# A change to a kernel

A Trainium2 kernel in Tile. Each change is traced through the code before it is run; then its result is given, and at the end why.

## The inputs

From the reference program:

~~~python
kernel_name = 'mk_conv_attn_hybrid_d4_conv_nhwc96_1f976d'
~~~

The reference program's inputs, by name, type and shape:

~~~text
x: float32 [4, 64, 64, 96]
L0_conv_in_proj_w: float32 [384, 96]
L0_conv_conv_w: float32 [192, 1, 3, 3]
L0_conv_conv_b: float32 [192]
L0_conv_x_proj_weight: float32 [4, 38, 192]
L0_conv_dt_projs_weight: float32 [4, 192, 6]
L0_conv_dt_projs_bias: float32 [4, 192]
L0_conv_A_logs: float32 [768, 16]
L0_conv_Ds: float32 [768]
L0_conv_out_norm_w: float32 [192]
L0_conv_out_norm_b: float32 [192]
L0_conv_out_proj_w: float32 [96, 192]
L1_conv_in_proj_w: float32 [768, 192]
L1_conv_conv_w: float32 [384, 1, 3, 3]
L1_conv_conv_b: float32 [384]
L1_conv_x_proj_w: float32 [4, 44, 384]
L1_conv_dt_w: float32 [4, 384, 12]
L1_conv_dt_b: float32 [4, 384]
L1_conv_A_logs: float32 [1536, 16]
L1_conv_Ds: float32 [1536]
L1_conv_out_norm_w: float32 [384]
L1_conv_out_norm_b: float32 [384]
L1_conv_out_proj_w: float32 [192, 384]
L2_attn_Wqkv: float32 [96, 288]
L2_attn_bqkv: float32 [288]
L2_attn_Wff: float32 [96, 96]
L2_attn_bff: float32 [96]
L2_ffn_W1: float32 [384, 96]
L2_ffn_b1: float32 [384]
L2_ffn_W2: float32 [96, 384]
L2_ffn_b2: float32 [96]
L3_attn_Wqkv: float32 [96, 288]
L3_attn_bqkv: float32 [288]
L3_attn_Wff: float32 [96, 96]
L3_attn_bff: float32 [96]
L3_ffn_W1: float32 [384, 96]
L3_ffn_b1: float32 [384]
L3_ffn_W2: float32 [96, 384]
L3_ffn_b2: float32 [96]
~~~

## The kernel

This version passes the check below. Parts that the changes do not touch are left out, as marked.

~~~python
from contextlib import ExitStack
from itertools import count
import concourse.bass as bass
import concourse.tile as tile
from concourse import mybir
F32 = mybir.dt.float32
F16 = mybir.dt.float16
F8 = mybir.dt.float8e5
AF = mybir.ActivationFunctionType
ALU = mybir.AluOpType
AX = mybir.AxisListType
PSUM = bass.MemoryType.PSUM
DRAM = bass.MemoryType.DRAM
ET = mybir.EngineType
IN_ORDER = {ET.PE, ET.DVE, ET.Activation, ET.Pool}
NB, HH, WW, CH = 4, 64, 64, 96
LTOK = HH * WW
WF = WW // 2 + 1
NST = 16
# ... lines 20 to 26 stand in the diff
        self.pre = pre
        self.NI, self.PI, self.KI = NI, P // NI, KI
        self.DI = C * self.PI
        self.NR, self.L, self.nat = NR, NR * 64, nat
        self.R, self.M = R, R + 2 * NST
        self.parts = parts
        self.rows = [(sum(rows[:i]), n) for i, n in enumerate(rows)]
        self.segs = [(sum(segs[:i]), n) for i, n in enumerate(segs)]
        self.eps = eps
CFG0 = Cfg("l0", 2, 1, HH, 0, 6, [(0, 32), (32, 64)], [8] * 8, [512] * 8, 1e-5)
CFG1 = Cfg("l1", 1, 2, WF, 1, 12, [(0, WF)], [8, 8, 6, 6, 5], [512, 512, 384, 384, 320], 1e-5)
def spread(flat, n, inner):
    return flat.rearrange("p (r i) -> p i r", i=inner)
class Env:
    def __init__(self, tc, psum, wide=1):
        self.tc, self.nc, self.psum, self.wide = tc, tc.nc, psum, wide
        self.plain = tc.nc.vector if wide > 1 else tc.nc.gpsimd
        self.later, self.queue, self.done = [], [], {None}
        self.key = self.task = self.wants = None
    def defer(self, fn):
        self.later.append(fn)
    def pool(self, name):
        return self.tc.tile_pool(name=name, bufs=1, reuse_waits="tile")
    def add(self, key, task):
        self.queue.append((key, task))
    def flush(self):
        later, self.later = self.later, []
        for fn in later:
            fn()
    def step(self, kind):
        self.flush()
        if self.task is None:
            if not self.queue:
                return False
            self.key, self.task = self.queue.pop(0)
# ... lines 62 to 64 left out
        try:
            self.wants = next(self.task)
        except StopIteration:
            assert not self.later
            self.done.add(self.key)
            self.task = self.wants = None
# ... lines 71 to 74 left out
    def finish(self):
        while self.task is not None or self.queue:
            self.step(self.wants)
def together(tasks, width):
    tasks, active = list(tasks), []
    while tasks or active:
        while tasks and len(active) < width:
            active.append(tasks.pop(0))
        for task in list(active):
            try:
                yield next(task)
            except StopIteration:
                active.remove(task)
class Inputs:
    def __init__(self, blk, sp, xf, chunks, half, nm, w):
        self.blk, self.sp, self.xf, self.half, self.nm, self.w = blk, sp, xf, half, nm, w
        self.todo = [
            (c, r, n) for c in chunks for p0, p1 in blk.cfg.parts for r, n in blk.rows_of(p0, p1, half == 0)
        ]
        self.ahead, self.wi = [], {}
        for _ in range(2):
            self.load()
    def load(self):
        if not self.todo:
            return
        sp, cfg, nc = self.sp, self.blk.cfg, self.blk.nc
        c, r, n = self.todo.pop(0)
        if c not in self.wi:
            t = sp.tile([CH, cfg.KI, 2, cfg.PI], F32, name=f"{cfg.pre}_wi_{self.nm}_{c}", tag=f"wi{self.w}", bufs=2)
            nc.sync.dma_start(out=t, in_=self.blk.w["inw"][:, :, :, c, :])
# ... lines 105 to 109 left out
        self.ahead.append((self.wi[c], x))
    def take(self):
        self.load()
        return self.ahead.pop(0)
class Block:
    def __init__(self, tc, pool, cfg, w, ident, dram):
        self.tc, self.nc, self.cfg, self.dram, self.w = tc, tc.nc, cfg, dram, w
        self.ident = ident
        nc = tc.nc
        def load(name, shape, src=None):
            t = pool.tile(list(shape), F32, name=f"{cfg.pre}_{name}", tag=f"{cfg.pre}{name}")
            nc.sync.dma_start(out=t, in_=w[name] if src is None else src)
            return t
        self.xpw = load("xpw", (P, C, 4, cfg.NI * cfg.M))
        self.dtw = load("dtw", (cfg.NI * cfg.M, 4, C * P))
        self.dtb = load("dtb", (P, C, 4))
        self.conv_b = load("conv_b", (P, C))
        self.lnw = load("lnw", (P, C))
        self.lnb = load("lnb", (P, C))
        self.mean_w = load("mean_w", (P, P))
        self.A = load("alog", (P, C, 4, NST))
        nc.scalar.activation(self.A, self.A, AF.Exp)
        nc.vector.tensor_scalar(self.A, self.A, -1.0, None, ALU.mult)
        self.eps = pool.tile([P, 1], F32, name=cfg.pre + "_eps", tag=cfg.pre + "eps")
        nc.vector.memset(self.eps, cfg.eps)
        self.skip = pool.tile([P, C, P], F32, name=cfg.pre + "_skip", tag=cfg.pre + "skip")
        self.diag = dram.tile([P, C, 9, P], F32, name=cfg.pre + "_diagd", tag=cfg.pre + "diagd")
        with tc.tile_pool(name=cfg.pre + "ini", bufs=1) as ip:
            ds = ip.tile([P, C, 4], F32, name=cfg.pre + "_ds", tag="ds")
            nc.sync.dma_start(out=ds, in_=w["ds"])
            dsum = ip.tile([P, C], F32, name=cfg.pre + "_dsum", tag="dsum")
            nc.vector.tensor_reduce(dsum, ds, AX.X, ALU.add)
            convw = self.convw = pool.tile([P, C, 9], F32, name=cfg.pre + "_convw", tag=cfg.pre + "convw")
            nc.sync.dma_start(out=convw, in_=w["conv_w"])
            for c in range(C):
                nc.vector.tensor_scalar(self.skip[:, c, :], ident, dsum[:, c : c + 1], None, ALU.mult)
                diag = ip.tile([P, 9, P], F32, name=f"{cfg.pre}_diag{c}", tag="diag", bufs=2)
                for t in range(9):
                    nc.vector.tensor_scalar(diag[:, t, :], ident, convw[:, c, t : t + 1], None, ALU.mult)
                nc.sync.dma_start(out=self.diag[:, c], in_=diag)
    def dram_tile(self, name, shape, g, bufs=NB):
        pre = self.cfg.pre
        return self.dram.tile(list(shape), F32, name=f"{pre}_{name}_{g}", tag=f"{pre}{name}", bufs=bufs)
    def in_proj(self, out, wi, half, xin, n):
        cfg = self.cfg
# ... lines 155 to 165 left out
    def rows_of(self, p0, p1, halo):
        cfg = self.cfg
# ... lines 168 to 170 left out
        blocks = [(r, min(8, hi - r)) for r in range(lo, hi, 8)]
        if blocks[-1][1] < 4 and len(blocks) > 1:
# ... lines 173 to 175 left out
            blocks = [(lo + sum(sizes[:i]), s) for i, s in enumerate(sizes)]
# ... lines 177 to 184 left out
    def project(self, E, g, io):
        nc, cfg = self.nc, self.cfg
        NR, xf, W = cfg.NR, io["xf"], min(E.wide, C)
        io["u"] = u = [self.dram_tile(f"u{j}", (P, C, cfg.L), g) for j in range(2)]
        PR = max(b - a for a, b in cfg.parts)
        def chunk(sp, inputs, c, w):
# ... lines 191 to 194 left out
            for p0, p1 in cfg.parts:
# ... lines 196 to 208 left out
                yield from self.visits(E, inputs, self.rows_of(p0, p1, True), 0, nm, to_pad)
# ... lines 210 to 215 left out
                for t in range(9 if vector else 0):
# ... lines 217 to 220 left out
                    if t == 0:
                        yield
                        nc.vector.tensor_scalar(o, v, k, self.conv_b[:, c : c + 1], ALU.mult, ALU.add)
                    else:
                        nc.vector.scalar_tensor_tensor(o, v, k, o, ALU.mult, ALU.add)
                    yield
                for r, n in cfg.rows:
# ... lines 228 to 245 left out
                if W == 1:
# ... lines 247 to 249 left out
                if W == 1:
                    yield from self.flip_part(sp, g, c, p0, p1, uh, u[1 - cfg.nat])
        with E.pool(f"{cfg.pre}pj{g}") as sp:
            if W == 1:
# ... lines 254 to 256 left out
                for c in range(C):
                    yield from chunk(sp, inputs, c, 0)
                return
            yield from together([chunk(sp, Inputs(self, sp, xf, [c], 0, g, c), c, c) for c in range(C)], W)
            nc.scalar.preload_act_table_set(EXP_LN)
    def flip_part(self, sp, g, c, p0, p1, uh, out):
        nc, cfg = self.nc, self.cfg
        pr, PR = p1 - p0, max(b - a for a, b in cfg.parts)
        ut = sp.tile([P, 64, PR], F32, name=f"ut_{cfg.pre}_{g}_{c}_{p0}", tag="h0", bufs=2)
        for w in range(0, 64, 8):
            yield LATE
# ... lines 268 to 274 left out
    def flip(self, E, g, io):
        cfg = self.cfg
        PR = max(b - a for a, b in cfg.parts)
        todo = [(c, p0, p1) for c in range(C) for p0, p1 in cfg.parts]
        with E.pool(f"{cfg.pre}fl{g}") as sp:
            def load(c, p0, p1):
                uh = sp.tile([P, PR * 64], F32, name=f"fl_{cfg.pre}_{g}_{c}_{p0}", tag="fl", bufs=2)
                n = (p1 - p0) * 64
                self.nc.sync.dma_start(out=uh[:, :n], in_=io["u"][cfg.nat][:, c, p0 * 64 : p1 * 64])
                return uh
            nxt = load(*todo[0])
            for _ in range(8):
                yield
            for n, (c, p0, p1) in enumerate(todo):
                uh, nxt = nxt, load(*todo[n + 1]) if n + 1 < len(todo) else None
                yield from self.flip_part(sp, g, c, p0, p1, uh, io["u"][1 - cfg.nat])
        yield
    def gate(self, E, g, io):
        nc, cfg = self.nc, self.cfg
        io["gz"] = gz = self.dram_tile("gz", (P, C, cfg.L), g)
        PR = max(b - a for a, b in cfg.parts)
        with E.pool(f"{cfg.pre}gt{g}") as sp:
            inputs = Inputs(self, sp, io["xf"], range(C), 1, g, 0)
            for _ in range(8):
                yield
            for c in range(C):
                for p0, p1 in cfg.parts:
                    nm, pr = f"{cfg.pre}_{g}_{c}_{p0}", p1 - p0
                    zh = sp.tile([P, PR * 64], F32, name=f"zh_{nm}", tag="h0", bufs=2)
                    def to_z(r, n, pz):
                        nc.scalar.copy(zh[:, (r - p0) * 64 : (r - p0 + n) * 64], pz[:, : n * 64])
                    yield from self.visits(E, inputs, self.rows_of(p0, p1, False), 1, nm, to_z)
                    yield BURST
                    nc.scalar.activation(zh[:, : pr * 64], zh[:, : pr * 64], AF.Silu)
# ... lines 309 to 321 stand in the diff
                yt = sp.tile([P, 2, 2, C * P], F32, name=f"yt_{nm}", tag=f"yt{b % W}", bufs=2)
                nc.sync.dma_start(
                    out=yt[: n * 64, 0], in_=yn[:, r * 64 : (r + n) * 64, :].rearrange("k t c -> t k c")
                )
                for m in range(n):
                    nc.sync.dma_start(out=yt[m * 64 : (m + 1) * 64, 1], in_=yo[r + m])
                ut = sp.tile([P, C, P], F32, name=f"ut_{nm}", tag=f"ut{b % W}", bufs=2)
# ... lines 329 to 336 stand in the diff
                for b, (r, nr) in blocks:
                    n = nr * 64
                    nm = f"{cfg.pre}_{g}_{r}"
                    z = sp.tile([P, C, 512], F32, name=f"zb_{nm}", tag=f"zb{w}")
                    nc.sync.dma_start(out=z[:, :, :n], in_=gz[:, :, r * 64 : r * 64 + n])
                    y = sp.tile([P, C, 512], F32, name=f"yb_{nm}", tag=f"yb{w}")
                    for i in range(0, nr, 2):
                        m = min(2, nr - i) * 64
                        yt, ut = nxt
                        more = next(todo, None)
                        nxt = load(*more) if more else None
# ... lines 348 to 353 left out
                        for c in range(C):
                            for k in range(4):
                                nc.tensor.matmul(
                                    ps[:, c, :m],
                                    yt[:m, k // 2, k % 2, c * P : (c + 1) * P],
                                    self.ident[:m, :m],
# ... lines 360 to 390 left out
                    for c in range(C if W == 1 else 0):
# ... lines 392 to 394 left out
                        nc.vector.tensor_tensor(y[:, c, :n], pz[:, :n], z[:, c, :n], ALU.mult)
                    if W > 1:
                        yield LATE
                    for c in range(C if W > 1 else 0):
                        nc.vector.scalar_tensor_tensor(
                            y[:, c, :n], y[:, c, :n], self.lnb[:, c : c + 1], z[:, c, :n], ALU.add, ALU.mult
                        )
                    yield
# ... lines 403 to 410 stand in the diff
        self.k, self.a, self.S, self.first, self.last = k, a, S, first, last
        self.rev = k >= 2
        self.nm = f"{self.cfg.pre}_{ph.g}_{k}_{a}"
# ... lines 414 to 425 stand in the diff
    nc = tc.nc
    NBK = SM // P
    NQ = NST // 4
    sp = ctx.enter_context(tc.tile_pool(name="scan", bufs=1))
    ps = ctx.enter_context(tc.tile_pool(name="scanps", bufs=1, space=PSUM))
# ... lines 431 to 439 stand in the diff
        z.u = sp.tile([P, C, SM], F32, name=f"us_{z.nm}", tag="us")
        nc.sync.dma_start(out=z.u[:, :, : z.S], in_=z.ph.io["u"][z.k % 2][:, :, z.a : z.a + z.S])
    def prepare(z):
        blk, cfg, k, S, nm = z.blk, z.cfg, z.k, z.S, z.nm
        rows = cfg.NI * cfg.M
        def room():
            return ps.tile([P, 512], F32, name=f"pp_{nm}", tag="pp")
        z.xd = blk.dram_tile("xd", (rows, SM), nm, bufs=4)
        if z.u is None:
# ... lines 449 to 454 left out
        for c in range(C):
            nc.tensor.matmul(px[:rows, :S], blk.xpw[:, c, k, :], u[:, c, :S], start=(c == 0), stop=(c == C - 1))
# ... lines 457 to 459 left out
        nc.scalar.copy(xs[:rows, :S], px[:rows, :S])
        nc.sync.dma_start(out=z.xd[:, :S], in_=xs[:rows, :S])
        yield
        z.delta = sp.tile([P, C, SM], F32, name=f"delta_{nm}", tag="delta", bufs=2)
        for c in range(C):
            pd = room()
            nc.tensor.matmul(pd[:, :S], blk.dtw[:, k, c * P : (c + 1) * P], xs[:rows, :S], start=True, stop=True)
            yield
            yield
            nc.scalar.activation(z.delta[:, c, :S], pd[:, :S], AF.Identity, bias=blk.dtb[:, c, k : k + 1])
# ... lines 470 to 476 left out
        pbv = pb[:, : NBK * rows].rearrange("p (b m) -> p b m", b=NBK)
        for i, (t, n) in enumerate(z.blocks):
            nc.tensor.transpose(pbv[:n, i, :], xs[:rows, t : t + n], ident[:rows, :rows])
        z.bt = sp.tile([P, NBK, rows], F32, name=f"bt_{nm}", tag=f"bt{cfg.pre}", bufs=2)
# ... lines 481 to 489 left out
        if z.after and z.after.ph.needs[z.after.k % 2] in E.done:
            load_u(z.after)
        yield
        z.dut = sp.tile([P, NBK, C, P], F32, name=f"dut_{nm}", tag="dut", bufs=2)
        for c in range(C):
            pt = room().rearrange("p (b d) -> p b d", b=NBK)
            for i, (t, n) in enumerate(z.blocks):
                nc.tensor.transpose(pt[:n, i, :], z.du[:, c, t : t + n], ident)
# ... lines 498 to 500 left out
    def broadcast(z, n, many, what):
        cfg, S = z.cfg, z.S
        NI, PI = cfg.NI, cfg.PI
        t = sp.tile([P, many, SM], F32, name=f"bc{what}_{z.nm}_{n}", tag=f"bc{what}", bufs=2)
        for i in range(NI):
            r = i * cfg.M + cfg.R + what * NST + n
            nc.sync.dma_start(
                out=t[i * PI : (i + 1) * PI, :, :S],
                in_=z.xd[r : r + many, :S].rearrange("(o n) l -> o n l", o=1).to_broadcast([PI, many, S]),
# ... lines 510 to 515 left out
    def make_bx(z, q):
        NI, PI, M, R = z.cfg.NI, z.cfg.PI, z.cfg.M, z.cfg.R
        for j in range(2):
            t = sp.tile([P, NBK, C, P], F32, name=f"bx_{z.nm}_{q}_{j}", tag="bx", bufs=4)
            z.bx[q, j] = t
            for b, (_, n) in enumerate(z.blocks):
                for i in range(NI):
                    m = i * M + R + 4 * q + j
                    ch = slice(i * PI, (i + 1) * PI)
# ... lines 525 to 528 left out
    class Pieces:
        def __init__(self, z, q, halves):
            self.gen, self.halves = make_bx(z, q), halves
            self.left = 2 * z.cfg.NI * len(z.blocks)
        def take(self, skip=False):
# ... lines 534 to 536 left out
            for _ in range(n):
                next(self.gen, None)
    def drain(gen):
        for _ in gen:
            pass
    turn = count()
    def room(st, j):
        return ps.tile([P, 512], F32, name=f"ab_{st.nm}_{j}", tag=f"ab{next(turn) % 3}")
# ... lines 545 to 560 left out
    def front_b(st):
        S = st.z.S
# ... lines 563 to 595 left out
    def multiply(st):
        z = st.z
        m, n = 4 - len(st.kept), 4 * st.q
# ... lines 599 to 605 left out
    def accumulate(st, hc, first=False, last=False):
        z = st.z
        if first:
            z.acc[st.c] = ps.tile([P, 512], F32, name=f"acc_{z.nm}_{st.c}", tag=f"acc{st.c}").rearrange(
                "p (b d) -> p b d", b=NBK
            )
        blocks = list(enumerate(z.blocks))
        for b, (t, m) in blocks[:: -1 if last else 1]:
            nc.tensor.matmul(
                z.acc[st.c][:m, b, :],
                hc[:, t : t + m],
                ident,
                start=(first and b == 0),
# ... lines 619 to 621 left out
    def add_rest(st):
        m = 4 - len(st.kept)
        for j in range(m):
            accumulate(st, st.h[:, j], last=(st.q == NQ - 1 and j == m - 1))
    def add_kept(st, j):
        accumulate(st, st.hk[j], first=(st.q == 0 and j == 0))
    def open_segment(z, before):
        if z.first:
# ... lines 630 to 634 left out
    def close_chunk(st):
        z, c = st.z, st.c
        y = sp.tile([P, NBK, P], F32, name=f"y_{st.nm}", tag="y", bufs=2)
        for lo, hi, n in z.runs:
            nc.scalar.copy(y[:n, lo:hi], z.acc[c][:n, lo:hi])
            t = z.a + lo * P
            nc.sync.dma_start(
                out=z.ph.io["y"][z.k % 2][z.k // 2, t : t + (hi - lo) * n, c * P : (c + 1) * P].rearrange(
# ... lines 643 to 646 left out
    steps = [Step(z, q, c) for z in segs for q in range(NQ) for c in range(C)]
    none = iter(())
    with tc.manual_schedule(engines=IN_ORDER):
        drain(prepare(segs[0]))
        drain(make_bx(segs[0], 0))
        fetch_b(segs[0], 0)
        fetch_c(segs[0], 0)
# ... lines 654 to 658 left out
        before = older = None
        more, pgen, pwants, at, due = Pieces(segs[0], 1, 4), none, None, 0, 0.0
        def prepare_more(kind):
# ... lines 662 to 664 left out
            pwants = next(pgen, LATE)
            return True
        def slot(kind, hold=False):
# ... lines 668 to 672 left out
            due = min(due + st.z.ph.rate / 3, 3.0)
            for _ in range(min(int(due), 1 + (due >= 2.0))):
                due -= E.step(kind)
        def burst():
            if BURST in (pwants, E.wants):
                E.flush()
            if pwants is BURST:
                return prepare_more(BURST)
            if E.wants is BURST:
# ... lines 682 to 684 left out
        for i, st in enumerate(steps):
            z, q, c, S = st.z, st.q, st.c, st.z.S
            nxt = steps[i + 1] if i + 1 < len(steps) else None
            if q == 0 and c == 0:
                after = z.after
                fresh = at == 0 or z.ph is not segs[at - 1].ph
                if fresh:
                    z.ph.io["y"] = [z.blk.dram_tile(f"y{j}", (2, z.cfg.L, C * P), z.ph.g) for j in range(2)]
                open_segment(z, segs[at - 1] if at else None)
                if after:
                    E.require(after.ph.needs[after.k % 2])
                pgen, pwants = prepare(after) if after else none, None
                at += 1
# ... lines 698 to 703 stand in the diff
                elif after:
                    drain(pgen)
                    more = Pieces(after, 0, 4)
                    fetch_b(after, 0)
            if c == 1:
                if q + 1 < NQ:
                    fetch_c(z, q + 1)
                elif after:
                    fetch_c(after, 0)
            if older:
                add_rest(older)
            if before and 3 in before.kept:
# ... lines 716 to 749 left out
            if 3 in st.kept:
                multiply_kept(st, 3)
            more.take(skip=long and c == C - 1)
            slot(LATE)
            older, before = before, st
        multiply(before)
        if 3 in before.kept:
# ... lines 757 to 761 left out
def normalized(E, ins, grp, eps, g, images, out, dram):
    nc = E.nc
    xn = dram.tile([CH, len(images), LTOK], F32, name=f"xn_{g}", tag="xn", bufs=NB)
    out["xf"] = xn
    bufs = 3 if E.wide == 1 else 16
    with E.pool(f"gn{g}") as sp:
        kept = {}
        def load(b, q):
            if E.wide > 1 and (b, q) in kept:
                return kept[b, q]
            x = sp.tile([CH, 512], F32, name=f"gx{int((b, q) in kept)}_{b}_{q}", tag="gx", bufs=bufs)
            nc.sync.dma_start(out=x, in_=ins["xT"][b, :, q * 512 : (q + 1) * 512])
            kept[b, q] = x
            return x
        if E.wide > 1:
            for b in images:
                for q in range(8):
                    load(b, q)
        yield
        for i, b in enumerate(images):
            st = sp.tile([CH, 8, 6], F32, name=f"gst_{b}", tag="gst", bufs=2)
            for q in range(8):
                x = load(b, q)
# ... lines 785 to 796 left out
            nc.vector.scalar_tensor_tensor(dv, dv, dv, mv[:, 1:2], ALU.mult, ALU.add)
# ... lines 798 to 804 left out
            for q in range(8):
                x = load(b, q)
                yield LATE
# ... lines 808 to 810 left out
def out0(images, ins, x0):
    def task(E, blk, sp, wo, y, r, nr, w):
# ... lines 813 to 835 left out
def out1(att, b):
    def task(E, blk, sp, wo, y, r, nr, w):
        nc = E.nc
        a = sp.tile([HH, 8, 2 * CH], F32, name=f"ab_{b}_{r}", tag=f"ab{w}")
        for i0 in range(0, nr, 2):
            m = min(2, nr - i0)
            po = E.psum(f"po1_{b}_{r}_{i0}")[:HH, : 4 * CH].rearrange("p (k c) -> p k c", k=2)
            for i in range(m):
                if i:
                    yield
                for c in range(C):
                    nc.tensor.matmul(
                        po[:, i, :],
                        y[:, c, (i0 + i) * HH : (i0 + i + 1) * HH],
                        wo[:, c, :],
                        start=(c == 0),
                        stop=(c == C - 1),
                    )
            E.defer(lambda i0=i0, m=m, po=po: nc.scalar.copy(a[:, i0 : i0 + m, :], po[:, :m, :]))
            yield
        nc.sync.dma_start(out=att[:, r : r + nr, :], in_=a[:, :nr, :])
    return task
def fourier(E, cst, x, b, dram, out):
    nc = E.nc
    xf = dram.tile([CH, 2, WF * HH], F32, name=f"xf_{b}", tag="xf", bufs=NB)
    out["xf"] = xf
    G = 12
    with E.pool(f"ff{b}") as sp:
        fw = sp.tile([WW, 2, WF], F32, name=f"fw_{b}", tag="fw")
        nc.sync.dma_start(out=fw, in_=cst["fw"])
        fh = sp.tile([2 * HH, 2 * HH], F32, name=f"fh_{b}", tag="fh")
        nc.sync.dma_start(out=fh, in_=cst["fh"])
        z = sp.tile([2 * HH, WF, CH], F32, name=f"z_{b}", tag="z")
        def load(c0):
            t = sp.tile([WW, HH, G], F32, name=f"xw_{b}_{c0}", tag="xw", bufs=2)
            nc.sync.dma_start(out=t, in_=x.rearrange("(h w) c -> w h c", w=WW)[:, :, c0 : c0 + G])
            return t
        nxt = load(0)
        for _ in range(6):
            yield
        for c0 in range(0, CH, G):
            xw, nxt = nxt, load(c0 + G) if c0 + G < CH else None
            pz = E.psum(f"pfz_{b}_{c0}")[:, : G * WF].rearrange("p (c k) -> p c k", c=G)
            for i in range(G):
                for r in range(2):
                    nc.tensor.matmul(
                        pz[r * HH : (r + 1) * HH, i, :], xw[:, :, i], fw[:, r, :], start=True, stop=True
# ... lines 883 to 889 left out
        for k0 in range(0, WF, 4):
            nk = min(4, WF - k0)
# ... lines 892 to 895 left out
            def put(k0=k0, nk=nk, px=px):
                xo = sp.tile([CH, 2, 4, HH], F32, name=f"xo_{b}_{k0}", tag="xo", bufs=2)
                nc.scalar.copy(xo[:, :, :nk, :], px[:CH, :nk].rearrange("p k r h -> p r k h"))
                nc.sync.dma_start(
                    out=xf[:, :, k0 * HH : (k0 + nk) * HH], in_=xo[:, :, :nk, :].rearrange("p r k h -> p r (k h)")
                )
            E.defer(put)
            yield
        yield
def inverse(E, cst, att, x, b, x1):
    nc = E.nc
    G, HC, WP = 32, 16, 64
    W = min(E.wide, CH // G)
    xs, xd = (t.rearrange("(h w) c -> w h c", w=WW) for t in (x, x1))
    with E.pool(f"fi{b}") as sp:
        ih = sp.tile([2 * HH, 2, HH], F32, name=f"ih_{b}", tag="ih")
# ... lines 912 to 914 left out
        def load(c0):
            a = sp.tile([2 * HH, WP, G], F32, name=f"at_{b}_{c0}", tag="at", bufs=max(W, 2))
            nc.gpsimd.memset(a[:, WF:, :], 0.0)
            for r in range(2):
                nc.sync.dma_start(
                    out=a[r * HH : (r + 1) * HH, :WF, :], in_=att[:, :, r * CH + c0 : r * CH + c0 + G]
                )
            return a
        def channels(c0, a, w):
            v = sp.tile([2 * WP, G, HH], F32, name=f"v_{b}_{c0}", tag=f"v{w}")
# ... lines 925 to 935 left out
            for h0 in range(0, HH, 2 * HC):
                xr = sp.tile([2 * WW, HC, G], F32, name=f"xr1_{b}_{c0}_{h0}", tag=f"xr{w}", bufs=2)
                po = E.psum(f"pio_{b}_{c0}_{h0}").rearrange("p (h c) -> p h c", h=HC)
                halves = [
                    (slice(k * WW, (k + 1) * WW), slice(h0 + k * HC, h0 + (k + 1) * HC)) for k in range(2)
# ... lines 941 to 947 left out
                nc.vector.tensor_tensor(xr, xr, po, ALU.add)
                for p, h in halves:
                    nc.sync.dma_start(out=xd[:, h, c0 : c0 + G], in_=xr[p])
        if W > 1:
            loads = [load(c0) for c0 in range(0, CH, G)]
            yield from together([channels(w * G, a, w) for w, a in enumerate(loads)], W)
        else:
            nxt = load(0)
            for _ in range(6):
                yield
            for c0 in range(0, CH, G):
                a, nxt = nxt, load(c0 + G) if c0 + G < CH else None
# ... lines 960 to 966 stand in the diff
        eps = sp.tile([P, 1], F32, name=f"tk_eps_{b}", tag="eps")
        nc.vector.memset(eps, 1e-5)
        mask = sp.tile([CH, CH], F32, name=f"tk_mask_{b}", tag="mask")
        nc.sync.dma_start(out=mask, in_=consts["head_mask"])
        xn = sp.tile([P, NT, A], F32, name=f"xn_{b}", tag="xn")
        if W == 1:
            id16 = sp.tile([P, P], F16, name=f"id16_{b}", tag="id16")
            nc.scalar.copy(id16, ident)
        nc.gpsimd.memset(xn[:, :, CH:A], 1.0)
        def weights(ly):
# ... lines 977 to 1006 stand in the diff
                t0, v = part
                for t in ts:
                    nc.scalar.activation(xn[:, t0 + t, :CH], xn[:, t0 + t, :CH], AF.Copy, scale=v[:, t : t + 1])
            n = NT // Q
            for i in range(n + 2):
                yield LATE
                if 1 <= i <= n:
                    nc.vector.tensor_reduce(parts[i - 1][1], sq, AX.X, ALU.add)
                if i < n:
# ... lines 1016 to 1018 left out
                    parts.append((t0, v))
                    xs, xq = x[:, t0 : t0 + Q, :], xn[:, t0 : t0 + Q, :CH]
                    nc.vector.tensor_reduce(m, xs, AX.X, ALU.add)
                    nc.vector.scalar_tensor_tensor(
                        xq,
                        m.rearrange("p (t o) -> p t o", o=1).to_broadcast([P, Q, CH]),
# ... lines 1025 to 1027 left out
                        ALU.add,
                    )
                if i >= 2:
                    scale(parts[i - 2], range(4, Q))
# ... lines 1032 to 1037 left out
                if i >= 1:
                    v = parts[i - 1][1]
                    nc.scalar.activation(v, v, AF.Ln, bias=eps, scale=1.0 / CH)
                    nc.scalar.activation(v, v, AF.Exp, scale=-0.5)
                    scale(parts[i - 1], range(4))
        def layer_norm(nm, p):
            t0, w = p * Q, p % W
            yield LATE
# ... lines 1046 to 1048 left out
            nc.vector.tensor_reduce(m, xs, AX.X, ALU.add)
            nc.vector.tensor_scalar(m, m, 1.0 / CH, None, ALU.mult)
            nc.vector.tensor_tensor(
                xq, xs, m.rearrange("p (t o) -> p t o", o=1).to_broadcast([P, Q, CH]), ALU.subtract
# ... lines 1053 to 1056 left out
            yield LATE
            nc.vector.tensor_reduce(v, sq, AX.X, ALU.add)
# ... lines 1059 to 1065 left out
        def small(rows, lhs, rhs, name, into):
            pw = E.psum(name)[:rows, : rhs.shape[1]]
            nc.tensor.matmul(pw, lhs, rhs, start=True, stop=True)
            E.defer(lambda: into(pw))
        def attend(nm, g, w, wo):
            pt = E.psum(f"pt_{nm}_{g}")[:A]
            for i in range(4):
                nc.tensor.transpose(pt[:, i * P : (i + 1) * P], xn[:, g * 4 + i, :], ident)
            xt = sp.tile([A, 512], F32, name=f"xt_{nm}_{g}", tag=f"xt{w}", bufs=1 + (W == 1))
# ... lines 1075 to 1077 left out
            for i in range(4):
                nc.tensor.matmul(po[:, i, :], xt[:, i * P : (i + 1) * P], wo, start=True, stop=True)
            xs = x[:, g * 4 : g * 4 + 4, :]
            yield
            E.defer(lambda: nc.vector.tensor_tensor(xs, xs, po, ALU.add))
            yield
        def feed(nm, g, w, q):
            pt = E.psum(f"ptf_{nm}_{g}")[:CH]
            for i in range(4):
                nc.tensor.transpose(pt[:, i * P : (i + 1) * P], xn[:, g * 4 + i, :CH], ident)
            x8 = sp.tile([CH, 512], F8, name=f"x8_{nm}_{g}", tag=f"x8{w}", bufs=1 + (W == 1))
            E.defer(lambda: nc.vector.tensor_copy(x8, pt, saturate=False))
            yield
            h16 = sp.tile([P, 3, 512], F16, name=f"h16_{nm}_{g}", tag=f"h16{w}")
            h8 = sp.tile([P, 3, 512], F8, name=f"h8_{nm}_{g}", tag=f"h8{w}")
            for j in range(3):
                ph = E.psum(f"ph_{nm}_{g}_{j}")
                nc.tensor.matmul(ph, q["w1"][:, j * P : (j + 1) * P], x8, start=True, stop=True)
                E.defer(lambda j=j, ph=ph: nc.scalar.copy(h16[:, j, :], ph))
                if W > 1:
                    yield LATE if j == 2 else None
# ... lines 1099 to 1101 left out
                nc.scalar.activation(h16[:, j, :], h16[:, j, :], AF.Relu, bias=q["b1"][:, j : j + 1])
# ... lines 1103 to 1105 left out
                E.defer(lambda j=j, pr=pr: nc.vector.tensor_copy(h8[:, j, :], pr, saturate=False))
                yield
            if W > 1:
                for j in range(3):
                    nc.vector.tensor_scalar(
                        h16[:, j, :], h16[:, j, :], q["b1"][:, j : j + 1], 0.0, ALU.add, ALU.max
                    )
                nc.vector.tensor_copy(h8, h16, saturate=False)
            yield
            po = E.psum(f"pfo_{nm}_{g}")[:, : 4 * CH].rearrange("p (t c) -> p t c", t=4)
            for i in range(4):
                for j in range(3):
                    nc.tensor.matmul(
                        po[:, i, :],
                        h8[:, j, i * P : (i + 1) * P],
                        q["w2"][:, j, :],
# ... lines 1122 to 1127 left out
            yield LATE
            E.plain.tensor_tensor(
                y16, y16, q["b2"].rearrange("p (o c) -> p o c", o=1).to_broadcast([P, 4, CH]), ALU.add
            )
            xs = x[:, g * 4 : g * 4 + 4, :]
            E.plain.tensor_tensor(xs, xs, y16, ALU.add)
        def part(ly, p, wo, q):
            nm, w = f"{b}_{ly}", p % W
            groups = range(p * Q // 4, (p + 1) * Q // 4)
            for g in groups:
                yield from attend(nm, g, w, wo)
            yield from layer_norm(nm + "f", p)
            for g in groups:
                yield from feed(nm, g, w, q)
            if ly == 2:
                yield from layer_norm(f"{b}_3a", p)
            else:
                t = slice(p * Q, (p + 1) * Q)
                nc.sync.dma_start(out=out[b].rearrange("(p t) c -> p t c", t=NT)[:, t], in_=x[:, t])
        parts = range(NT // Q)
        if W > 1:
            yield from together([layer_norm(f"{b}_2a", p) for p in parts], W)
# ... lines 1150 to 1157 stand in the diff
                yield from norm_all(nm + "a")
            pg = E.psum(f"pg_{nm}")[:A, :A]
            for t in range(NT):
                nc.tensor.matmul(pg, xn[:, t, :], xn[:, t, :], start=(t == 0), stop=(t == NT - 1))
                if t % 4 == 3:
                    yield
            gs = sp.tile([A, A], F32, name=f"gs_{nm}", tag="gs")
            nc.scalar.copy(gs, pg)
            yield
# ... lines 1167 to 1175 left out
            wo = sp.tile([A, CH], F32, name=f"wo_{nm}", tag="wo")
            small(A, q["wqt"], pw, f"pe_{nm}", lambda t: nc.vector.tensor_tensor(wo, t, q["bff"], ALU.add))
            yield
            if W > 1:
                yield from together([part(ly, p, wo, q) for p in parts], W)
                continue
            for g in range(NT // 4):
                yield from attend(nm, g, 0, wo)
            yield from norm_all(nm + "f")
            for g in range(NT // 4):
                yield from feed(nm, g, 0, q)
        if W == 1:
            nc.sync.dma_start(out=out[b].rearrange("(p t) c -> p t c", t=NT), in_=x)
        yield
def build(tc, ins, consts, out):
    nc = tc.nc
    with ExitStack() as ctx:
        cp = ctx.enter_context(tc.tile_pool(name="const", bufs=1))
        dram = ctx.enter_context(tc.tile_pool(name="dram", bufs=1, space=DRAM))
        nc.scalar.preload_act_table_set(EXP_LN)
        ident = cp.tile([P, P], F32, name="ident", tag="ident")
        nc.sync.dma_start(out=ident, in_=consts["ident"])
        grp = cp.tile([CH, CH], F32, name="grp", tag="grp")
        nc.sync.dma_start(out=grp, in_=consts["group"])
        geps = cp.tile([P, 1], F32, name="geps", tag="geps")
        nc.vector.memset(geps, 1e-5)
        pairs = [dict(images=range(2 * g, 2 * g + 2)) for g in range(2)]
        def begin0(E, g):
            io = pairs[g]
            yield from normalized(E, ins, grp, geps, g, io["images"], io, dram)
            yield from blk[0].project(E, g, io)
        def alone(ctx, task, arg):
            ps = ctx.enter_context(tc.tile_pool(name="aloneps", bufs=8, space=PSUM))
            E = Env(tc, lambda name: ps.tile([P, 512], F32, name=name, tag="ps"), wide=4)
            E.add(None, task(E, arg))
            return E
        head = ctx.enter_context(ExitStack())
        begin = alone(head, begin0, 0)
        begin.step(None)
        blk = [
            Block(tc, cp, cfg, {k[3:]: v for k, v in ins.items() if k.startswith(cfg.pre)}, ident, dram)
            for cfg in (CFG0, CFG1)
        ]
# ... lines 1219 to 1224 stand in the diff
            yield from blk[0].gate(E, g, pairs[g])
        def end0(E, g):
            io = pairs[g]
            put = out0(io["images"], ins, x0)
            yield from blk[0].gated(
                E, g, io, lambda E, *a: put(E, blk[0], *a)
            )
            yield
        def begin1(E, b):
            io = single[b]
# ... lines 1235 to 1255 stand in the diff
            [(end1, 1)],
            [(end1, 2)],
        ]
        begin.finish()
        head.close()
# ... lines 1261 to 1268 stand in the diff
def _constants(np):
    n, k = np.arange(WW), np.arange(WF)
    aw = 2 * np.pi * (np.outer(n, k) % WW) / WW
    cw, sw = np.cos(aw), np.sin(aw)
    sw[:, 0] = sw[:, WF - 1] = 0.0
    ah = 2 * np.pi * (np.outer(n, n) % HH) / HH
    ch, sh = np.cos(ah), np.sin(ah)
    rw, rh = 1 / np.sqrt(WW), 1 / np.sqrt(HH)
    fold = np.where((k == 0) | (k == WF - 1), 1.0, 2.0)[:, None]
    g = np.arange(CH)
    c = {
        "ident": np.eye(128),
# ... lines 1281 to 1285 left out
        "iw": np.concatenate([v for m in (cw, -sw) for v in (m.T * fold * rw, np.zeros((WW - WF, WW)))]),
    }
    return {k: np.ascontiguousarray(v, np.float32) for k, v in c.items()}
def _block_inputs(np, cfg, g):
    NI, PI, M, R = cfg.NI, cfg.PI, cfg.M, cfg.R
    def chan(v):
        v = v.reshape((C, PI) + v.shape[1:])
        v = v.transpose((1, 0) + tuple(range(2, v.ndim)))
        return np.concatenate([v] * NI)
    def dirs(v):
        v = v.reshape((4, cfg.DI) + v.shape[1:])
        return chan(v.transpose((1, 0) + tuple(range(2, v.ndim))))
    inw = g["in_proj_w"].reshape(2, C, PI, CH, cfg.KI).transpose(3, 4, 0, 1, 2)
# ... lines 1299 to 1301 left out
    for i in range(NI):
        half = slice(i * PI, (i + 1) * PI)
# ... lines 1304 to 1306 left out
    wo = g["out_proj_w"]
    if cfg.KI == 2:
        wo = wo.reshape(CH, 2, cfg.DI).transpose(1, 0, 2).reshape(2 * CH, cfg.DI)
# ... lines 1310 to 1312 left out
    return {
# ... lines 1314 to 1321 left out
        "wo": chan(wo.T),
# ... lines 1323 to 1326 left out
def kernel(**inputs):
    import numpy as np
    import concourse.bacc as bacc
    from concourse.bass_utils import run_bass_kernel_spmd
    a = {k: np.asarray(v) for k, v in inputs.items()}
    data = {
        "x": a["x"].reshape(NB, LTOK, CH),
        "xT": a["x"].reshape(NB, LTOK, CH).transpose(0, 2, 1),
    }
    for cfg, pre, names in (
        (CFG0, "L0_conv_", ("x_proj_weight", "dt_projs_weight", "dt_projs_bias")),
        (CFG1, "L1_conv_", ("x_proj_w", "dt_w", "dt_b")),
    ):
        g = {k[len(pre) :]: v for k, v in a.items() if k.startswith(pre)}
        g.update({new: g[old] for new, old in zip(("x_proj", "dt_w", "dt_b"), names)})
        data.update({f"{cfg.pre}_{k}": v for k, v in _block_inputs(np, cfg, g).items()})
    for ly in (2, 3):
        at, ff = f"L{ly}_attn_", f"L{ly}_ffn_"
        data[f"l{ly}_wqkv"] = np.concatenate([a[at + "Wqkv"], a[at + "bqkv"][None]])
        data[f"l{ly}_wff"] = a[at + "Wff"]
        data[f"l{ly}_wqt"] = data[f"l{ly}_wqkv"][:, :CH].T
        data[f"l{ly}_bff"] = np.concatenate([np.zeros((CH, CH), np.float32), a[at + "bff"][None]])
        data[f"l{ly}_w1"] = a[ff + "W1"].T
        data[f"l{ly}_b1"] = a[ff + "b1"].reshape(3, 128).T
        data[f"l{ly}_w2"] = a[ff + "W2"].T.reshape(3, 128, CH).transpose(1, 0, 2)
        data[f"l{ly}_b2"] = a[ff + "b2"][None]
    nc = bacc.Bacc("TRN2", target_bir_lowering=False, num_devices=1)
    arrays, ins, consts = {}, {}, {}
    for into, group in ((ins, data), (consts, _constants(np))):
        for name, v in group.items():
            v = np.ascontiguousarray(v)
            arrays[f"in_{name}"] = v
            into[name] = nc.dram_tensor(
                f"in_{name}", v.shape, mybir.dt.from_np(v.dtype), kind="ExternalInput"
            ).ap()
    out = nc.dram_tensor("out_0", (NB, LTOK, CH), F32, kind="ExternalOutput").ap()
    with tile.TileContext(nc) as tc:
        build(tc, ins, consts, out)
    r = run_bass_kernel_spmd(nc, [arrays], core_ids=[0])
    return r.results[0]["out_0"].reshape(NB, HH, WW, CH)
~~~

## The check

Each version is built for the chip and then run in the instruction-level simulator with its race detector on. The run must end, and the outputs must be finite and agree with the reference within bounds. A version can fail by a data race, a semaphore race, a deadlock, NaN or inf, wrong values, a read of memory that it has not written, or a refusal by the build. The simulator fills memory that was never written with NaN and refuses most reads of bytes that still belong to an earlier tile. Tile gives a tile its slot at its first write; tiles of one tag take their slots in the order in which the code first writes them, while other ready work may be reordered; a deadlock over slots is found when the kernel is built. The race detector takes semaphore waits and drains, with what follows from them, as order. Queue order serves between TensorE's matmuls and transposes, except in the row-tile case below; on another engine it does not order a compute instruction's write after an earlier compute instruction's read, whatever the distance. It also counts as data races, when nothing orders them, two engines on one PSUM bank and 32-partition quadrant, reads included; two matmuls from different row tiles of one tiling mode into one bank and quadrant; and two Pool instructions in which different Q7 cores both read or both write the same 16 partitions, the cores being counted from each operand's start partition. A wait on an engine's compute instruction covers its earlier compute instructions. Most reads of SBUF or PSUM bytes last written under another tensor's name are refused, padding included.

## Change 1, to the kernel above

~~~diff
--- before.py
+++ after.py
@@ -20,7 +20,7 @@
 C, P = 3, 128
 SM = 512
 LATE, BURST = "late", "burst"
-RATES = [1.6, 2.35, 2.85, 2.85, 2.85, 2.85]
+RATES = [1.6, 2.35, 2.9, 2.9, 2.9, 3.2]
 EXP_LN = "natural_log_exp_and_others"
 class Cfg:
     def __init__(self, pre, NI, KI, NR, nat, R, parts, rows, segs, eps):
@@ -309,13 +309,14 @@
                     nc.scalar.preload_act_table_set(EXP_LN)
                     nc.sync.dma_start(out=gz[:, c, p0 * 64 : p1 * 64], in_=zh[:, : pr * 64])
                     yield
-    def gated(self, E, g, io, out_proj):
+    def gated(self, E, g, io, out_proj, part=slice(None)):
         nc, cfg = self.nc, self.cfg
         W = min(E.wide, 3)
         yn, yo = io["y"][cfg.nat], io["y"][1 - cfg.nat].rearrange("k (w r) c -> r w k c", r=cfg.NR)
         u, gz = io["u"][cfg.nat], io["gz"]
-        with E.pool(f"{cfg.pre}nm{g}") as sp:
-            wo = sp.tile([P, C, self.w["wo"].shape[2]], F32, name=f"{cfg.pre}_wo_{g}", tag="wo")
+        first = list(enumerate(cfg.rows))[part][0][0]
+        with E.pool(f"{cfg.pre}nm{g}_{first}") as sp:
+            wo = sp.tile([P, C, self.w["wo"].shape[2]], F32, name=f"{cfg.pre}_wo_{g}_{first}", tag="wo")
             nc.sync.dma_start(out=wo, in_=self.w["wo"])
             def load(b, i, r, n):
                 nm = f"{cfg.pre}_{g}_{r}"
@@ -329,8 +330,10 @@
                 nc.sync.dma_start(out=ut[:, :, : n * 64], in_=u[:, :, r * 64 : (r + n) * 64])
                 return yt, ut
             def worker(w):
-                blocks = list(enumerate(cfg.rows))[w::W]
+                blocks = list(enumerate(cfg.rows))[part][w::W]
                 todo = iter([(b, i, r + i, min(2, n - i)) for b, (r, n) in blocks for i in range(0, n, 2)])
+                if not blocks:
+                    return
                 nxt = load(*next(todo))
                 for _ in range(9 if W == 1 else 3):
                     yield
@@ -403,8 +406,9 @@
                     yield from out_proj(E, sp, wo, y, r, nr, w)
             yield from together([worker(w) for w in range(W)], W)
 class Phase:
-    def __init__(self, blk, g, io, needs, side, rate):
+    def __init__(self, blk, g, io, needs, side, rate, order=(0, 2, 1, 3), parts=None):
         self.blk, self.g, self.io, self.needs, self.side, self.rate = blk, g, io, needs, side, rate
+        self.order, self.parts = order, parts
 class Seg:
     def __init__(self, ph, k, a, S, first, last):
         self.ph, self.blk, self.cfg = ph, ph.blk, ph.blk.cfg
@@ -414,12 +418,12 @@
         self.blocks = [(t, min(P, S - t)) for t in range(0, S, P)]
         full = S // P
         self.runs = [(0, full, P)] + ([(full, full + 1, S % P)] if S % P else [])
-        self.bx, self.b, self.c, self.acc, self.u, self.after = {}, {}, {}, {}, None, None
+        self.bx, self.b, self.c, self.acc, self.u, self.after, self.task = {}, {}, {}, {}, None, None, None
 class Step:
     def __init__(self, z, q, c):
         self.z, self.q, self.c = z, q, c
         self.nm = f"{z.nm}_{q}_{c}"
-        self.kept = (0, 3) if (C * q + c) % 2 else (0,)
+        self.kept = (0, 3) if (C * q + c) % (2 * z.cfg.KI) == 1 else (0,)
         self.hk = {}
         self.px, self.ay = {}, {}
 def scans(tc, ctx, phases, ident):
@@ -431,9 +435,12 @@
     E = Env(tc, lambda name: ps.tile([P, 512], F32, name=name, tag="ms"))
     segs = []
     for ph in phases:
-        for k in (0, 2, 1, 3):
+        for k in ph.order:
             order = ph.blk.cfg.segs[::-1] if k >= 2 else ph.blk.cfg.segs
             segs += [Seg(ph, k, a, S, i == 0, i == len(order) - 1) for i, (a, S) in enumerate(order)]
+            if ph.parts and k == ph.order[-1]:
+                for i, z in enumerate(segs[1 - len(order) : -1]):
+                    z.task = (ph.parts, i)
     for z, after in zip(segs, segs[1:]):
         z.after = after
     def load_u(z):
@@ -698,6 +705,9 @@
             if fresh and q == 0 and c == C - 1:
                 for fn, arg in z.ph.side:
                     E.add((fn, arg), fn(E, arg))
+            if z.task and q == 0 and c == C - 1:
+                fn, arg = z.task
+                E.add(z.task, fn(E, arg))
             if c == 0:
                 if q + 1 < NQ:
                     fetch_b(z, q + 1)
@@ -960,7 +970,30 @@
                 yield from channels(c0, a, 0)
         yield
 NT = LTOK // P
-def tokens(E, ins, consts, ident, x1, b, out):
+def quantized(E, cp, ins, quant):
+    nc = E.nc
+    shapes = (("w1", [CH, 4 * CH]), ("w2", [P, 3, CH]), ("b1", [P, 3]), ("b2", [P, CH]))
+    with E.pool("qw") as sp:
+        loaded = []
+        for ly in (2, 3):
+            for name, shape in shapes:
+                t = sp.tile(shape, F32, name=f"{name}_{ly}", tag=f"{name}{ly}")
+                src = ins[f"l{ly}_{name}"]
+                nc.sync.dma_start(out=t, in_=src.to_broadcast([P, CH]) if name == "b2" else src)
+                loaded.append((ly, name, shape, t))
+        for _ in range(6):
+            yield
+        for ly, name, shape, t in loaded:
+            keep = cp if name in ("w1", "w2") else sp
+            r = keep.tile(shape, F8, name=f"q{name}_{ly}", tag=f"q{name}{ly}")
+            yield LATE
+            nc.vector.tensor_copy(r, t, saturate=False)
+            if keep is sp:
+                r, q = cp.tile(shape, F32, name=f"k{name}_{ly}", tag=f"k{name}{ly}"), r
+                nc.vector.tensor_copy(r, q)
+            quant[ly][name] = r
+    yield
+def tokens(E, ins, consts, ident, x1, b, out, quant):
     nc = E.nc
     A, Q, W = CH + 1, 8, E.wide
     with E.pool(f"tk{b}") as sp:
@@ -977,30 +1010,17 @@
             nm, w, bufs = f"{b}_{ly}", {}, min(W, 2)
             for name, shape in (
                 ("wqkv", [A, 3 * CH]), ("wqt", [CH, A]), ("wff", [CH, CH]), ("bff", [A, CH]),
-                ("w1", [CH, 4 * CH]), ("w2", [P, 3, CH]), ("b1", [P, 3]), ("b2", [P, CH]),
             ):
                 t = w[name] = sp.tile(shape, F32, name=f"{name}_{nm}", tag=name, bufs=bufs)
-                src = ins[f"l{ly}_{name}"]
-                nc.sync.dma_start(out=t, in_=src.to_broadcast([P, CH]) if name == "b2" else src)
-            yield w
-            for name in ("w1", "w2", "b1", "b2"):
-                t = w[name]
-                r = sp.tile(list(t.shape), F8, name=f"q{name}_{nm}", tag=f"q{name}", bufs=bufs)
-                yield LATE
-                nc.vector.tensor_copy(r, t, saturate=False)
-                if name in ("b1", "b2"):
-                    nc.vector.tensor_copy(t, r)
-                else:
-                    w[name] = r
-        loads = [weights(ly) for ly in (2, 3)]
-        ws = [next(loads[0])] + ([next(loads[1])] if W > 1 else [])
+                nc.sync.dma_start(out=t, in_=ins[f"l{ly}_{name}"])
+            w.update(quant[ly])
+            return w
+        ws = [weights(ly) for ly in ((2, 3) if W > 1 else (2,))]
         yield
         x = sp.tile([P, NT, CH], F32, name=f"tok_{b}", tag="tok")
         nc.sync.dma_start(out=x, in_=x1.rearrange("(p t) c -> p t c", t=NT))
-        yield
-        yield
-        for load in loads[: len(ws)]:
-            yield from load
+        for _ in range(6 if W == 1 else 2):
+            yield
         def norm_all(nm):
             parts = []
             def scale(part, ts):
@@ -1150,8 +1170,7 @@
         for ly in (2, 3):
             nm = f"{b}_{ly}"
             if len(ws) < ly - 1:
-                ws.append(next(loads[1]))
-                yield from loads[1]
+                ws.append(weights(3))
             q = ws[ly - 2]
             wq = q["wqkv"]
             if W == 1:
@@ -1219,6 +1238,9 @@
         x0 = [dram.tile([LTOK, CH], F32, name=f"x0_{b}", tag=f"x0_{b}") for b in range(NB)]
         x1 = [dram.tile([LTOK, CH], F32, name=f"x1_{b}", tag=f"x1_{b}") for b in range(NB)]
         single = [dict() for _ in range(NB)]
+        quant = {2: {}, 3: {}}
+        def quant0(E, g):
+            yield from quantized(E, cp, ins, quant)
         def flip0(E, g):
             yield from blk[0].flip(E, g, pairs[g])
         def gate0(E, g):
@@ -1235,21 +1257,23 @@
             yield from fourier(E, consts, x0[b], b, dram, io)
             yield from blk[1].project(E, b, io)
             yield from blk[1].gate(E, b, io)
+        atts = [dram.tile([HH, WF, 2 * CH], F32, name=f"att_{b}", tag=f"att{b}") for b in range(NB)]
+        def norm1(E, b, part):
+            put = out1(atts[b], b)
+            yield from blk[1].gated(E, b, single[b], lambda E, *a: put(E, blk[1], *a), part)
+            yield
+        def last1(E, i):
+            yield from norm1(E, NB - 1, slice(i, i + 1))
         def end1(E, b):
-            io = single[b]
-            att = dram.tile([HH, WF, 2 * CH], F32, name=f"att_{b}", tag="att", bufs=NB)
-            put = out1(att, b)
-            yield from blk[1].gated(
-                E, b, io, lambda E, *a: put(E, blk[1], *a)
-            )
-            yield
-            rest = tokens(E, ins, consts, ident, x1[b], b, out)
+            att = atts[b]
+            yield from norm1(E, b, slice(len(CFG1.rows) - 2 if b == NB - 1 else 0, None))
+            rest = tokens(E, ins, consts, ident, x1[b], b, out, quant)
             if E.wide > 1:
                 yield next(rest)
             yield from inverse(E, consts, att, x0[b], b, x1[b])
             yield from rest
         sides = [
-            [(flip0, 0), (begin0, 1), (gate0, 0), (gate0, 1)],
+            [(flip0, 0), (begin0, 1), (gate0, 0), (gate0, 1), (quant0, 0)],
             [(end0, 0), (begin1, 0), (begin1, 1)],
             [(end0, 1), (begin1, 2), (begin1, 3)],
             [(end1, 0)],
@@ -1261,8 +1285,12 @@
         needs = [[None, (flip0, 0)], [(begin0, 1)] * 2]
         with ExitStack() as inner:
             phases = [Phase(blk[0], g, pairs[g], needs[g], sides[g], RATES[g]) for g in range(2)] + [
-                Phase(blk[1], b, single[b], [(begin1, b)] * 2, sides[2 + b], RATES[2 + b]) for b in range(NB)
+                Phase(blk[1], b, single[b], [(begin1, b)] * 2, sides[2 + b], RATES[2 + b]) for b in range(NB - 1)
             ]
+            b = NB - 1
+            phases.append(
+                Phase(blk[1], b, single[b], [(begin1, b)] * 2, sides[2 + b], RATES[2 + b], (1, 3, 2, 0), last1)
+            )
             scans(tc, inner, phases, ident)
         with ExitStack() as tail:
             alone(tail, end1, 3).finish()
~~~

### Trace

1. The diff, in order:
- `RATES`: side-task pace for phases 2 to 5. No buffers.
- `gated(..., part=slice(None))`: pool and `wo` names gain `first`; each worker takes `[part][w::W]` and returns if empty.
- `Phase`: gains `order` and `parts`. `Seg`: gains `task`.
- `Step.kept`: modulus becomes `2 * z.cfg.KI`, touching `hk`, `h` and the accumulate counts.
- `scans`: segments follow `ph.order`; tasks go to some segments of the last direction and are queued at `q == 0 and c == C - 1`.
- `quantized`: new side task, pool `qw`, results in the const pool.
- `tokens`: takes `quant`; `weights` becomes a plain function.
- `build`: `quant0`, `atts`, `norm1`, `last1`; a last phase with order `(1, 3, 2, 0)`.

2. `kept`. `CFG0` has KI = 1, so the test is modulo 2 equal to 1, as before. `CFG1` has KI = 2: over `C * q + c` = 0..11 the values 1, 5 and 9 keep (0, 3), the others (0,). `multiply` and `add_rest` both use `4 - len(st.kept)`, so a (0,) step handles 3 terms in the rest and 1 kept, and a (0, 3) step handles 2 and 2. The stop condition `st.q == NQ - 1 and j == m - 1` uses the same `m`. Step 11 is now (0,), and `if 3 in before.kept` after the loop skips its body. The `hk` allocation is left out; what is printed is consistent.

3. `quantized`. Does each tile have a writer before its reader? `t` is filled by DMA, `r` by `tensor_copy(r, t)`; for b1 and b2 `r, q = cp.tile(...), r` makes `r` the F32 const tile, and `tensor_copy(r, q)` reads the F8 tile just written. The tuple's right side is evaluated first, so `q` is the F8 tile. The Vector engine may write SBUF in either dtype. Tags carry `ly`, so no slot is shared. The const results are w1 at 384 B, w2 at 288 B, b1 at 12 B and b2 at 384 B per layer, about 2.1 KiB for both; the total cannot be formed.

4. `quant` as a Python dict. `w.update(quant[ly])` needs it filled when `tokens` is traced. `quant0` is the last entry of `sides[0]`; `step` takes `self.queue.pop(0)`, so it completes before `(end1, 0)`, first queued in phase 3. `ws` holds one entry for W = 1; at `ly == 3`, `len(ws) < 2` appends `weights(3)`. That closes.

5. `gated` with a part. For the tail, `slice(len(CFG1.rows) - 2, None)` is `slice(3, None)`: blocks 3 and 4, `first` = 3. W = 3 there, so workers 0 and 1 get one block each and worker 2 gets none; `if not blocks: return` comes before `next(todo)`, and `together` removes the ended task. For `last1`, `slice(i, i + 1)` gives one block, W = 1. Pool names differ by `first`, and `nm` carries the row `r`. That closes.

6. Task placement. `CFG1.segs` has 5 entries. `segs[1 - len(order) : -1]` is `segs[-4:-1]`, the last direction's segments 1, 2, 3, carrying parts 0, 1, 2. A task is queued at q = 0, c = 2 of segment i + 1. The intent is that part i needs only what segment i of the last direction has stored. Segment sizes 512, 512, 384, 384, 320 equal 64 times the row counts 8, 8, 6, 6, 5, so this holds if the last direction writes, forward, the layout that `gated` reads by contiguous rows.

7. Does it? `Cfg("l1", 1, 2, WF, 1, 12, ...)` against `(pre, NI, KI, NR, nat, R, ...)` gives NR = 33 and nat = 1. So `yn, yo = io["y"][cfg.nat], io["y"][1 - cfg.nat].rearrange("k (w r) c -> r w k c", r=cfg.NR)` makes `yn` = `y[1]` and `yo` = `y[0]`. The store is `z.ph.io["y"][z.k % 2][z.k // 2, t : ...]`. With order `(1, 3, 2, 0)`, directions 1 and 3 fill `y[1]`, direction 2 fills `y[0][1]`, and last, direction 0 fills `y[0][0]`, forward since `rev` is `k >= 2`. The direction still in progress therefore writes `yo`, not `yn`.

8. Indices for part 0, row r = 0: `yo[r + m]` addresses l = w * 33 + r for w = 0..63, which is 0, 33, ..., 2079. When the task is queued, segment 0 has stored l = 0..511, reaching w = 15 (495). From w = 16 (528) upwards `y[0][0]` has no store in program order. Part 2, rows 16 to 21, reaches 63 * 33 + 21 = 2100, beyond segments 0 to 2 (l < 1408).

9. Could older bytes fill the gap? `y` comes from `dram_tile(f"y{j}", ..., z.ph.g)` with `bufs=NB` = 4, tag `l1y0`, and four L1 phases b = 0..3. Phase 3 takes a tile of its own, which no earlier phase used. The half `[0]` is written only by k = 0.

10. Could dependency tracking delay the read until the later segments? Tile takes dependencies from the order in which the code traces accesses. A read traced before a store makes the later store wait, not the read. Nothing printed makes the task require the remaining segments: `E.add(z.task, fn(E, arg))` only queues it, and `E.require` concerns `needs`.

11. Could the queue be so far behind that the parts run after the scan? `(end1, 2)` is queued in segment 0 of this phase and precedes the parts. The phase has 20 * 12 = 240 scan steps, and the pace is raised to 3.2 with `due` growing by `rate / 3` per slot. If each step has about three slots, roughly 768 side steps fit, with direction 0 starting near 576. The length of `end1` cannot be counted exactly because lines are left out, but its blocks (17 row pairs), three channel groups and two token layers come to several hundred yields, and the three parts need about a hundred more. The pace appears meant to place them before the end. Only if all three parts start after the last segment is stored would the fault vanish; that is the remaining uncertainty.

12. Other reads. `yn` = `y[1]` is complete after directions 1 and 3, and `u` and `gz` come from `begin1`. The tail's parts 3 and 4 run after `scans`, so both `y` tiles are complete for them. `atts[3]` rows 0 to 21 come from `last1` and rows 22 to 32 from the tail, so `inverse` reads a fully written tile.

13. Weighing. The main finding is that `last1` loads `yo` columns of `y[0][0]` before direction 0 has stored them, into `yt`, which TensorE then sums through the identity. Those DRAM bytes were never written and hold the simulator's NaN, so the first event is a read of unwritten memory, with NaN as its consequence. It depends on the queue reaching a part during direction 0, which the pace makes likely. No race or space fault was found elsewhere. The forecast is a failure by reading unwritten memory.

Verdict before the run: it reads memory that it has not written, or goes out of bounds (chance of passing: 9 in 100).

### Result

The version produced NaN or inf.

~~~text
NonfiniteError: l1_y0_3_94820 has 18432 nan elements, 37.5%
~~~

## Trying a fix

Step 8 found this. In `l1_y0_3`, 18432 NaN elements are 48 rows of 384, 37.5% of the 64 * 2 * 384 that one `yo[r + m]` load reads: w = 16 to 63 of half 0. The last direction must write `y[1]`, forward.

~~~diff
--- before.py
+++ after.py
@@ -1290,5 +1290,5 @@
             b = NB - 1
             phases.append(
-                Phase(blk[1], b, single[b], [(begin1, b)] * 2, sides[2 + b], RATES[2 + b], (1, 3, 2, 0), last1)
+                Phase(blk[1], b, single[b], [(begin1, b)] * 2, sides[2 + b], RATES[2 + b], (0, 2, 3, 1), last1)
             )
             scans(tc, inner, phases, ident)
~~~

Directions 0 and 2 now complete `y[0]`, and direction 3 completes its half of `y[1]`. Direction 1 then stores `y[1][0]` forward, so segment i supplies the contiguous rows of part i. Tile counts and space stay the same, and both entries of `needs` are the same key. The remaining risk is a fault in the parts, the tail or the `kept` change that the NaN hid; the printed lines show none. Chance of passing: 90 in 100.

The patched version passed the check.

The run confirms that ending on direction 1 cures the fault in the simulator; the patched version was not run on a chip. It adds no wait and gives up none of the early parts or their overlap with the scan. The cause's "must write `y[1]`, forward" is too strong: direction 3 last, with the parts taken from the high rows down, would also store whole rows before they are read, as would queuing the parts after the last segment.

## Why change 1 failed

A part may read only elements whose stores, by this direction or an earlier one, are traced before its loads. Tile makes a load wait for stores traced before it, and not for stores traced later.

Before the change, the last batch's `gated` ran only in the tail, after `scans` had traced every direction, so the order of the directions did not matter to it.

A chip would be harmed, by the code: the load would fetch whatever that DRAM held (not run).

The trace in hindsight. The forecast was right in cause: an unwritten part of `y[0][0]`, with NaN following, which is how the message reports it. Steps 7 and 8 decided it, and they hold. Step 11 rested on a guess about slots and left-out lines. The failing result settles its doubt: part 0 was read with only segment 0 in `y[0][0]`. It also shows all 384 columns of segment 0 stored by then, which left-out lines had hidden. The patched version, which differs only in the order of the last phase, passed.

To carry over. When work is started on a tensor while its last producer is still running, check which index order each reader uses: a prefix stored in contiguous order need not cover a strided, transposed read. Every element that an early read touches must have its store before the read in program order; reading the unfinished tensor in the order in which it is stored is one way to get that, and starting the read after the last store is another.
